# A change to a kernel

A Trainium2 kernel in raw Bass. Each change is traced through the code before it is run; then its result is given, and at the end why.

## The inputs

From the reference program:

~~~python
kernel_name = 'mk_seq_postln_d1_jaxref_r8_9b6055'
~~~

The reference program's inputs, by name, type and shape:

~~~text
L0_attn_x: float32 [8, 512, 128]
L0_attn_Wq: float32 [128, 128]
L0_attn_bq: float32 [128]
L0_attn_Wk: float32 [128, 128]
L0_attn_bk: float32 [128]
L0_attn_Wv: float32 [128, 128]
L0_attn_bv: float32 [128]
L0_attn_Wo: float32 [128, 128]
L0_attn_bo: float32 [128]
L0_attn_phase: float32 [16, 3]
L0_attn_threshold: float32 []
L0_attn_temperature: float32 []
L0_ffn_wg: float32 [8, 128]
L0_ffn_bg: float32 [8]
L0_ffn_Wgate: float32 [8, 512, 128]
L0_ffn_Wup: float32 [8, 512, 128]
L0_ffn_Wdown: float32 [8, 128, 512]
~~~

## The kernel

This version passes the check below. Parts that the changes do not touch are left out, as marked.

~~~python
import math
from contextlib import ExitStack
import numpy as np
import concourse.bass as bass
from concourse import mybir
F32 = mybir.dt.float32
BF16 = mybir.dt.bfloat16
F16 = mybir.dt.float16
I32 = mybir.dt.int32
U32 = mybir.dt.uint32
ALU = mybir.AluOpType
ACT = mybir.ActivationFunctionType
AX = mybir.AxisListType
P = 128
B, L, H = 8, 512, 128
T = B * L
NH, HD = 16, 8
NE, HID = 8, 512
NT = T // P
QB = 4
NU = NH * (B // QB)
KC = L // P
UC = QB * L
ROWS = 6 * HD
MROW = 64
NF = 5
QK_LOADS = 7 * 16
RING = 4
ET = 2 * T // P + NE
# ... lines 30 to 36 stand in the diff
TPMS = 0.3
TWO_PI = 2.0 * math.pi
# ... lines 39 to 45 stand in the diff
    eng.wait_ge(sem, value)
def wait_alone(eng, turn, sem, value):
    wait(eng, sem, value)
    if not isinstance(value, int):
        eng.sem_inc(turn, 1)
def build(nc, a, out):
    ctx = ExitStack()
    with ctx:
# ... lines 54 to 64 left out
        y_dram = dram("expert_rows", (2 * T + ET * P, H))
        arena = sb("arena", [P, 16384])
        probs = [arena[:, 2048 * i:2048 * (i + 1)] for i in range(KC)]
# ... lines 68 to 70 left out
        qkr = [arena[:, 3072 + 1024 * i:4096 + 1024 * i].rearrange("p (s t) -> p s t", s=2) for i in range(2)]
        parts = [arena[:, 5120 + 1536 * i:6656 + 1536 * i].bitcast(BF16).rearrange(
            "p (n s t) -> p n s t", n=3, s=2) for i in range(2)]
        tok_tiles = lambda ap: ap.rearrange("p (t c) -> p t c", c=H)
        x1 = tok_tiles(arena[:, 0:NT * H])
        oT = [arena[:, 4096 + 512 * i:4608 + 512 * i] for i in range(2)]
        aT = [arena[:, 5120 + 512 * i:5632 + 512 * i] for i in range(2)]
# ... lines 78 to 98 stand in the diff
        lg, mx, asg, psel = (table(k).rearrange("p (t e) -> p t e", e=NE) for k in range(4))
        oh = [table(4 + k).rearrange("p (t e) -> p t e", e=NE) for k in range(2)]
        inc, exc, posn = (table(6 + k).rearrange("p (e t) -> p e t", e=NE) for k in range(3))
        ix = table(9).bitcast(U32).rearrange("p (t e) -> p t e", e=NE)
        zer = table(10)
        cmp = spare[:, 11 * 256:11 * 256 + ET * NE].rearrange("p (t e) -> p t e", e=NE)
        xs = [spare[:, 3400 + H * i:3400 + H * (i + 1)] for i in range(XR)]
        v_cur = [sb(f"v_cur{i}", [P, NT, HD + 1]) for i in range(2)]
        mask = [sb(f"mask{i}", [P, KC, L]) for i in range(2)]
        sg = [mask[0][:, i, :] for i in range(2)]
        sel = mask[0][:, 0:2, :].rearrange("p k (b c) -> p (k b) c", c=P)
        hh = [mask[0][:, 2 + i, :] for i in range(2)]
        stats = mask[1][:, 2, 0:NT * 6].rearrange("p (t c) -> p t c", c=6)
# ... lines 112 to 117 stand in the diff
        xT = [[e_buf[1][:, 0, P * i + 64 * n:P * i + 64 * (n + 1)].bitcast(F16) for n in range(2)] for i in range(2)]
        fac = [sb(f"fac{i}", [NF, 2, 8, 64]) for i in range(2)]
        o_sb = [sb(f"o_sb{i}", [P, L]) for i in range(2)]
        xbo = sb("xbo", [P, NT, H])
        wgate = sb("wgate", [P, NE * HID])
        xb = [wgate[:, b * L:(b + 1) * L] for b in range(B)]
# ... lines 124 to 130 stand in the diff
        ang = sb("ang", [P, 3, 64])
        rnd = sb("rnd", [P, 3, 64])
        aby = sb("aby", [P, 3, 64])
# ... lines 134 to 137 left out
        bias = sb("bias", [P, 5])
        cpack = sb("cpack", [P, C_COLS])
        ident, tri = cpack[:, 0:P], cpack[:, P:2 * P]
        pos = cpack[:, 2 * P:2 * P + 5 * 64].rearrange("p (k t) -> p k t", k=5)
        iota8, iotat = cpack[:, C_COLS - ET - NE:C_COLS - ET], cpack[:, C_COLS - ET:C_COLS]
        ipack = sb("ipack", [P, 3 + 2 + NE])
        ph, bqk, wr = ipack[:, 0:3], ipack[:, 3:5], ipack[:, 5:5 + NE]
        rows = sb("rows", [P, 2 * H + NE + 2])
        bvb, bob, bgb, tt = rows[:, 0:H], rows[:, H:2 * H], rows[:, 2 * H:2 * H + NE], rows[:, 2 * H + NE:]
        bias2 = sb("bias2", [P, 1])
        neg_max = sb("neg_max", [P, RING, 16])
        m_parts = sb("m_parts", [16, RING, 2, P], BF16)
        sd = sb("sd", [P, NT])
        rstd = sb("rstd", [P, NT])
# ... lines 152 to 163 left out
        edp = sb("edp", [P, NT])
        banks = [ctx.enter_context(nc.psum_tensor(f"bank{i}", [P, 1024], F32)) for i in range(4)]
        st = [banks[0], banks[1]]
        sm = [banks[2][:, 0:512], banks[2][:, 512:1024]]
        pv = banks[3][:, 0:512]
        misc = banks[3][:, 512:1024]
        names = """consts_loaded weights_loaded expert_w_loaded trig_ready sincos_ready
        factors_ready proj_ready v_ready evac_done v_used split_step split_done xbo_ready
        st_ready exp_done sm_ready sm_done mt_ready mt_used msub
        val_ready val_used clamp_done ln_done sub_done mask_ready
# ... lines 174 to 187 stand in the diff
            with eng.Fori(first + 1, last - (1 if peel_last else 0)) as g:
                body(g)
            if peel_last:
                body(last - 1)
        @block.sync
        def _(sp):
            sp.dma_start(xb[0], a["xT"][:, 0:L]).then_inc(s2["x_loaded"][0], 16)
            for t, n in ((ipack, "ipack"), (cpack, "cpack")):
                sp.dma_start(t[:], a[n]).then_inc(S["consts_loaded"], 16)
            for b in range(2, B, 2):
                sp.dma_start(xb[b], a["xT"][:, b * L:(b + 1) * L]).then_inc(s2["x_loaded"][b], 16)
# ... lines 199 to 202 left out
            def load_fac(slot_, hv):
                for s, dr in ((0, f_dram), (1, g_dram)):
                    sp.dma_start(fac[slot_][:, s], dr[bass.ds(hv * 8, 8)].rearrange("c f t -> f c t")
                                 ).then_inc(s2["fac_loaded"][slot_], 16)
            def load_qk(r, head, q):
                at = 0
                for n in (3, 2, 1):
                    rows = slice(at * HD, (at + n) * HD)
                    sp.dma_start(qs[r][rows, :], qk_dram[3 - n, 0, bass.ds(head * HD, HD), q * UC:(q + 1) * UC]
                                 .unsqueeze(0).broadcast_to([n, HD, UC])).then_inc(s2["qk_loaded"][r], 16)
                    sp.dma_start(ks[r][rows, :], qk_dram[0:n, 1, bass.ds(head * HD, HD), q * UC:(q + 1) * UC]
                                 ).then_inc(s2["qk_loaded"][r], 16)
                    at += n
                sp.dma_start(qs[r][MROW:MROW + 2, :], ks[r][MROW + 2:MROW + 4, :]).then_inc(s2["qk_loaded"][r], 16)
            def store_max(r):
                for n in range(2):
                    sp.dma_start(qs[r][MROW + n:MROW + n + 1, :], m_parts[:, r, n, :]
                                 ).then_inc(s2["m_loaded"][r], 16)
            def store_o(par, head, q):
                for b in range(QB):
                    c = (q * QB + b) * L
                    sp.dma_start(o_dram[bass.ds(head, 1), :, c:c + L], o_sb[par][32 * b:32 * b + HD + 1, :]
                                 ).then_inc(s2["o_stored"][par], 16)
            def store_parts(b):
                sp.wait_ge(S["split_done"], b + 1)
                sp.dma_start(qk_dram[:, :, :, b * L:(b + 1) * L].rearrange("n s p t -> p n s t"),
                             parts[b % 2]).then_inc(s2["parts_stored"][b % 2], 16)
            load_fac(0, 0)
            load_fac(1, 1)
            sp.wait_ge(S["zeroed"], 2)
            for q in range(2):
                for b in range(4 * q, 4 * q + 4):
                    store_parts(b)
                for i in range(2):
                    sp.wait_ge(s2["parts_stored"][i], 16 * 2 * (q + 1))
# ... lines 238 to 241 left out
            def attend(g):
                peeled = isinstance(g, int)
                for r in range(4):
                    u = 4 * g + r
                    lastg = peeled and g == NU // 4 - 1
                    if not (lastg and r == 3):
                        wait_alone(sp, S["sp_turn"], S["mt_used"], u + 2)
# ... lines 249 to 256 left out
                    if not (peeled and u == 0):
                        wait_alone(sp, S["sp_turn"], S["pv_evac"], u)
                        store_o((r + 1) % 2, 2 * g + (r - 1) // 2, (r + 1) % 2)
                    hf = 2 * g + r // 2 + 2
                    if r % 2 == 0 and not (peeled and g == NU // 4 - 1):
                        wait_alone(sp, S["sp_turn"], S["val_ready"], 4 * hf - 4)
                        load_fac((r // 2) % 2, hf)
                    if not lastg:
# ... lines 265 to 278 stand in the diff
                    wait_alone(sp, S["sp_turn"], S["aT_ready"], 2 * g + i - 1)
# ... lines 280 to 302 stand in the diff
            def project(b):
                i = b % 2
                pe.wait_ge(s2["x_loaded"][b], 16)
                wait(pe, S["evac_done"], b - 1)
                for s in range(2):
                    last = mm(st[i][:, s * L:(s + 1) * L], wqkvo[:, s, :], xb[b], start=True, stop=True)
                last.then_inc(S["proj_ready"], 1)
                wait(pe, S["v_used"], b - 1)
# ... lines 311 to 314 left out
            def s_chunk(r, b, c, k):
                pe.wait_ge(S["sm_done"], k - 1) if not (isinstance(k, int) and k < 2) else None
                mm(sm[c % 2], qs[r][:, b * L + c * P:b * L + (c + 1) * P], ks[r][:, b * L:(b + 1) * L],
                   start=True, stop=True).then_inc(S["sm_ready"], 1)
            def turn_max(r, u):
                pe.wait_ge(S["sm_done"], 16 * (u + 1))
                nc.tensor.transpose(misc[0:16, 0:P], neg_max[:, r, :], ident).then_inc(S["mt_ready"], 1)
# ... lines 322 to 326 left out
            for b in range(B):
                project(b)
                if b in (3, 5, 7):
                    for v in range(b - 3, b - 1):
                        if v % 4 == 0:
                            pe.wait_ge(s2["fac_loaded"][v // 4], 32)
                        wait(pe, S["val_used"], v)
                        mask_arg(v // 4, v % 4)
            pe.wait_ge(S["evac_done"], B)
            pe.wait_ge(S["v_used"], B)
            for u in range(2):
                pe.wait_ge(s2["qk_loaded"][u], QK_LOADS)
# ... lines 339 to 343 left out
            def sums(par, kc, n, u):
                pe.wait_ge(S["pool_mul"], n + 1)
                pe.wait_ge(S["dve_mul"], n + 1)
                if kc == 0:
                    wait(pe, S["pv_evac"], u)
                hpar, q = par
# ... lines 350 to 353 left out
            def attend(g):
                peeled = isinstance(g, int)
                for r in range(4):
# ... lines 357 to 359 left out
                    for kc in range(KC):
                        n = 4 * u + kc
                        if kc == 0:
                            pe.wait_ge(s2["m_loaded"][r], 32 * (g + 1))
                            if not last_s:
                                pe.wait_ge(s2["qk_loaded"][r2], QK_LOADS * (g + (1 if r < 2 else 2)))
                        for half in range(2):
                            wait(pe, S["exp_done"], 2 * n + half - 1)
# ... lines 368 to 375 left out
                        if kc == 0 and not (peeled and u == NU - 1):
                            wait(pe, S["val_used"], 6 + 2 * u) if not (peeled and u > NU - 4) else None
                            turn_max((r + 1) % 4, u + 1)
                        if kc in (1, 2) and not (peeled and u + 3 >= NU):
                            if kc == 1:
                                pe.wait_ge(S["mt_used"], u + 2)
                                hv = (r + 3) // 2
                                pe.wait_ge(s2["fac_loaded"][hv % 2], 32 * (g + 1 + hv // 2))
# ... lines 384 to 388 left out
                        if not (peeled and n < 2):
                            pn = (kc + 2) % 4
                            pr = r if kc >= 2 else r - 1
                            if pn == 0 and pr % 2 == 0:
                                pe.wait_ge(S["v_cur_ready"], 2 * g + (pr // 2) + 1)
# ... lines 394 to 396 left out
            loop(pe, 0, NU // 4, attend, True)
            for n in (NU * KC - 2, NU * KC - 1):
                sums((1, 1), n % 4, n, NU - 1)
            pe.wait_ge(S["consts_loaded"], 48)
            pe.wait_ge(S["rden_ready"], 1)
            pe.wait_ge(S["sel_loaded"], 16)
# ... lines 403 to 408 stand in the diff
                if b + 1 < B:
                    spread(b + 1)
                pe.wait_ge(S["aT_ready"], b + 1)
                wait(pe, S["resid_ready"], b - 1)
                for c in range(4):
# ... lines 414 to 443 stand in the diff
            def turn_x(r, i, g):
                pe.wait_ge(s2["xs_loaded"][r], 16 * (g + 1))
                wait(pe, S["xlo_ready"], i)
                nc.tensor.transpose(xtp, xs[r], ident).then_inc(S["xT_ready"], 1)
            def expert_of(i):
                return pe.value_load(te[0:1, bass.ds(i, 1)], min_val=0, max_val=(NE - 1) * HID)
            def gate_up(r, i, e):
                pe.wait_ge(S["xlo_ready"], i + 1)
                wait(pe, S["h_ready"], i - 1)
# ... lines 453 to 459 left out
            def down(r, i, e):
                pe.wait_ge(S["h_ready"], i + 1)
                wait(pe, S["yo_ready"], i - 1)
# ... lines 463 to 482 left out
        def _(act):
            A = nc.scalar.activation
# ... lines 485 to 488 left out
            for b in range(1, B, 2):
                act.dma_start(xb[b], a["xT"][:, b * L:(b + 1) * L]).then_inc(s2["x_loaded"][b], 16)
            act.wait_ge(S["trig_ready"], 1)
            A(sn[:], ang[:], ACT.Sin)
            A(cs[:], aby[:], ACT.Sin, bias=bias[:, 0:1], scale=-1.0).then_inc(S["sincos_ready"], 1)
            nc.scalar.preload_act_table_set("natural_log_exp_and_others")
            def project(b):
                i = b % 2
                act.wait_ge(S["proj_ready"], b + 1)
                wait(act, s2["parts_stored"][i], 16 * (b // 2))
# ... lines 499 to 507 left out
            def mask_ln(w, par):
                act.wait_ge(S["clamp_done"], w + 1)
                wait(act, S["mask_ready"], w)
                A(l_buf[:], e_buf[par][:], ACT.Ln, bias=bias[:, 4:5], scale=1e-6)
                A(e_buf[par][:], e_buf[par][:], ACT.Ln, bias=bias[:, 1:2]).then_inc(S["ln_done"], 1)
            def mask_fin(w, hpar, pair):
                act.wait_ge(S["sub_done"], w + 1)
                A(mask[hpar][:, 2 * pair:2 * pair + 2, :], l_buf[:], ACT.Exp, scale=TPMS).then_inc(S["mask_ready"], 1)
            def take_v(head, par):
                nc.scalar.copy(v_cur[par][:], v_all[:, head]).then_inc(S["v_cur_ready"], 1)
# ... lines 518 to 529 left out
            act.wait_ge(S["v_used"], B)
            nc.scalar.copy(v_cur[0][:], v_all[:, 0]).then_inc(S["v_cur_ready"], 1)
            act.wait_ge(S["split_done"], B)
            for i in range(2):
                act.wait_ge(s2["parts_stored"][i], 16 * 4)
            def attend(g):
                peeled = isinstance(g, int)
                for r in range(4):
                    u = 4 * g + r
                    for kc in range(KC):
                        n = 4 * u + kc
                        wait(act, S["pv_step"], n - 3)
# ... lines 542 to 553 left out
                        if kc == 2 and not (peeled and u + 2 >= NU):
                            if True:
                                hv = (r + 2) // 2
                                wait(act, S["pool_mul"], 8 * (2 * g + hv - 1))
                                wait(act, S["dve_mul"], 8 * (2 * g + hv - 1))
                                mask_fin(u + 2, hv % 2, r % 2)
                        if kc == 3 and r % 2 and not (peeled and u == NU - 1):
                            wait(act, S["pv_step"], 8 * (2 * g + r // 2))
                            take_v(2 * g + r // 2 + 1, (r // 2 + 1) % 2)
            def copy_sums(u, par, g, r):
                act.wait_ge(S["pv_step"], 4 * (u + 1))
                wait(act, s2["o_stored"][par], 64 * (2 * g + (0 if r == 0 else (r - 1) // 2)) if r else 64 * (2 * g - 1))
                nc.scalar.copy(o_sb[par][:], pv).then_inc(S["pv_evac"], 1)
            loop(act, 0, NU // 4, attend, True)
            act.wait_ge(S["pv_step"], NU * KC)
            act.wait_ge(s2["o_stored"][1], 64 * (NU // 2 - 1))
            nc.scalar.copy(o_sb[1][:], pv).then_inc(S["pv_evac"], 1)
            act.wait_ge(S["expert_w_loaded"], 48)
# ... lines 572 to 582 stand in the diff
            def x_high(r, i):
                act.wait_ge(S["xT_ready"], i + 1)
                wait(act, S["gu_ready"], i - 1)
# ... lines 586 to 592 stand in the diff
                for r in range(XR):
                    i = XR * g + r
                    if not (peeled and i + 1 >= ET):
                        x_high((r + 1) % XR, i + 1)
                    act.wait_ge(S["gu_ready"], i + 1)
                    wait(act, S["h_ready"], i - 1)
                    A(sg[r % 2], banks[r % 2][:, 0:512], ACT.Silu, scale=1.0 / (SX * SW)
                      ).then_inc(S["silu_done"], 1)
                    if not (peeled and i < 1):
# ... lines 602 to 609 stand in the diff
                nc.gpsimd.memset(arena[:, 8192 + 1024 * i:8192 + 1024 * (i + 1)], 0.0)
                last = nc.gpsimd.memset(arena[:, 12288 + 1024 * i:12288 + 1024 * (i + 1)], 0.0)
            last.then_inc(S["zeroed"], 1)
            pool.wait_ge(S["zeroed"], 1)
            for i in range(RING):
                last = nc.gpsimd.memset(ks[i][MROW:MROW + 2, :], 1.0)
            last.then_inc(S["zeroed"], 1)
            pool.wait_ge(S["zeroed"], 2)
            pool.wait_ge(S["consts_loaded"], 48)
            for b in range(B):
                pool.wait_ge(S["p1_ready"], b + 1)
                nc.gpsimd.tensor_tensor(parts[b % 2][:, 2], qkr[b % 2], parts[b % 2][:, 1], ALU.subtract
# ... lines 622 to 636 stand in the diff
                nc.gpsimd.tensor_tensor(xbb, xbb, bob.unsqueeze(1).broadcast_to([P, 4, H]), ALU.add
                                        ).then_inc(S["xbo_ready"], 1)
            for w, wt in enumerate((wgate, wup)):
                pool.wait_ge(S["w_scaled"], w + 1)
                nc.gpsimd.tensor_tensor(wpart[w][1], wt[:], wpart[w][0], ALU.subtract).then_inc(S["w_split"], 1)
            def gather(r, i):
                wait_alone(pool, S["pool_turn"], S["meta_ready"], i + 1)
                wait_alone(pool, S["pool_turn"], S["xT_ready"], i - XR + 1)
# ... lines 645 to 650 stand in the diff
            def expert(g):
                peeled = isinstance(g, int)
                for r in range(XR):
                    i = XR * g + r
                    if not (peeled and i + AHEAD >= ET):
                        gather((r + AHEAD) % XR, i + AHEAD)
                    wait_alone(pool, S["pool_turn"], S["yo_ready"], i + 1)
                    nc.gpsimd.indirect_dma_start(
# ... lines 659 to 664 stand in the diff
            chain = [0]
            def link(ins):
                chain[0] += 1
                ins.then_inc(S["dlink"], 1)
                dve.wait_ge(S["dlink"], chain[0])
            V.memset(bias[:, 0:1], math.pi / 2)
            V.memset(bias[:, 1:2], 1.0)
# ... lines 672 to 675 left out
            V.memset(pv, 0.0).then_inc(S["pv_init"], 1)
# ... lines 677 to 704 left out
            V.tensor_tensor(gq[:, 4, :], cs[:, 2, :], cs[:, 0, :], ALU.mult).then_inc(S["factors_ready"], 1)
            def project(b):
                i = b % 2
                dve.wait_ge(S["v_ready"], b + 1)
                V.tensor_tensor(
# ... lines 710 to 712 left out
                    ALU.add).then_inc(S["v_used"], 1)
                dve.wait_ge(S["evac_done"], b + 1)
                wait(dve, S["split_done"], b - 1)
                V.tensor_tensor(qkr[i], qkf[i], parts[i][:, 0], ALU.subtract).then_inc(S["split_step"], 1)
# ... lines 717 to 722 left out
            def split_max(r, u):
                dve.wait_ge(S["mt_ready"], u + 1)
                V.tensor_copy(m_parts[:, r, 0, :], misc[0:16, 0:P]).then_inc(S["msub"], 1)
# ... lines 726 to 728 left out
            def clamp(w, par):
                dve.wait_ge(S["val_used"], 2 * w + 2)
                V.tensor_scalar(e_buf[par][:], e_buf[par][:], 1e18, None, ALU.min).then_inc(S["clamp_done"], 1)
            def difference(w, par):
                dve.wait_ge(S["ln_done"], w + 1)
                V.tensor_tensor(l_buf[:], l_buf[:], e_buf[par][:], ALU.subtract).then_inc(S["sub_done"], 1)
            for b in range(B):
                project(b)
                if b in (3, 5, 7):
                    clamp((b - 3) // 2, (b - 3) // 2 % 2)
                if b in (4, 6):
                    difference((b - 4) // 2, (b - 4) // 2)
# ... lines 741 to 751 stand in the diff
                peeled = isinstance(g, int)
                for r in range(4):
                    u = 4 * g + r
                    for kc in range(KC):
                        n = 4 * u + kc
                        if kc == 0 and not (peeled and u == NU - 1):
                            split_max((r + 1) % 4, u + 1)
                        if not (peeled and u >= NU - 2):
                            for c in range(2):
                                row_max((r + 2) % 4, 4 * kc + c, 16 * (u + 2) + 4 * kc + c)
# ... lines 762 to 768 stand in the diff
                        if kc == 1 and not (peeled and u + 2 >= NU):
                            difference(u + 2, r % 2)
# ... lines 771 to 777 stand in the diff
                V.tensor_tensor(x1[:, 4 * b:4 * b + 4, :], st[b % 2][:, L:2 * L].rearrange("p (c d) -> p c d", c=4),
                                xbo[:, 4 * b:4 * b + 4, :], ALU.add).then_inc(S["resid_ready"], 1)
# ... lines 780 to 785 stand in the diff
                i = b % 2
                dve.wait_ge(s2["oT_loaded"][i], 16 * (b // 2 + 1))
                dve.wait_ge(S["bc_ready"], b + 1)
                wait(dve, S["y_ready"], b - 1)
# ... lines 790 to 816 stand in the diff
                                       ixf[:, :, s].unsqueeze(2).broadcast_to([P, NT, NE]), ALU.is_equal)
            link(last)
            V.tensor_tensor(asg, oh[0], oh[1], ALU.add).then_inc(S["count_ready"], 1)
            dve.wait_ge(S["slots_ready"], 1)
            before = misc[:, 0:256].rearrange("p (e t) -> p e t", e=NE)
            total = misc[:, 256:512]
            link(V.tensor_tensor_scan(inc.rearrange("p e t -> p (e t)"), zer, total, 0.0, ALU.add, ALU.add))
# ... lines 824 to 838 left out
            link(V.tensor_scalar(edp[:], edl[:], 1.0, None, ALU.add))
            link(V.reciprocal(gatew[:, 0:NT], edp[:]))
            V.tensor_tensor(gatew[:, NT:2 * NT], gatew[:, 0:NT], edl[:], ALU.mult)
            link(V.tensor_copy(pos_i, slotf[:].rearrange("p s t -> p (s t)")))
            V.tensor_scalar(pos_m, pos_i, P - 1, None, ALU.bitwise_and)
            link(V.tensor_scalar(pos_d, pos_i, 7, None, ALU.arith_shift_right))
# ... lines 845 to 866 stand in the diff
            link(V.tensor_tensor(src, src, tef[:], ALU.add))
            link(V.tensor_tensor(dst, dst, tef[:], ALU.add))
            link(V.tensor_scalar(src, src, -1.0, 0.0, ALU.add, ALU.max))
# ... lines 870 to 877 stand in the diff
                                       ).then_inc(S["xlo_ready"], 1)
            def h_mul(r, i):
                dve.wait_ge(S["silu_done"], i + 1)
                wait(dve, S["yt_ready"], i - 1)
                V.scalar_tensor_tensor(hh[r % 2], banks[r % 2][:, 512:1024], 1.0 / (SX * SW), sg[r % 2],
                                       ALU.mult, ALU.mult).then_inc(S["h_ready"], 1)
# ... lines 884 to 886 left out
            def expert(g):
                peeled = isinstance(g, int)
                for r in range(XR):
                    i = XR * g + r
                    if not (peeled and i + AHEAD >= ET):
                        take_meta((r + AHEAD) % XR, i + AHEAD, g + (1 if r + AHEAD >= XR else 0))
                    if not (peeled and i + 1 >= ET):
# ... lines 894 to 918 stand in the diff
    p = (np.arange(L, dtype=f) / f(L) * f(TWO_PI)).astype(f).reshape(8, 64)
    half = p * f(0.5)
    pos = np.stack([p, p, half, np.cos(half.astype(np.float64)).astype(f), np.sin(half.astype(np.float64)).astype(f)], 1)
    pos = np.tile(pos, (NH, 1, 1))
    sel = np.zeros((P, B, P), f)
    for h in range(NH):
        for b in range(B):
# ... lines 926 to 928 left out
    return {
# ... lines 930 to 940 left out
        "c_route": c(np.concatenate([np.tile(np.arange(P, dtype=f), (P, 1)), empty, tok + 1, tok + T + 1], 1)),
# ... lines 942 to 956 left out
~~~

## The check

Each version is built for the chip and then run in the instruction-level simulator with its race detector on. The run must end, and the outputs must be finite and agree with the reference within bounds. A version can fail by a data race, a semaphore race, a deadlock, NaN or inf, wrong values, a read of memory that it has not written, or a refusal by the build. The simulator fills memory that was never written with NaN and refuses most reads of bytes that still belong to an earlier tile.

## Change 1, to the kernel above

~~~diff
--- before.py
+++ after.py
@@ -30,7 +30,8 @@
 XR = 8
 AHEAD = 4
 EW = (NE - 1) * HID + P
-OH = 7
+OG = 8
+YT = 4
 SX, SW = 256.0, 64.0
 C_COLS = 2 * P + 5 * 64 + NE + ET
 EPS = 1e-5
@@ -39,7 +40,8 @@
 C1 = 6.28125
 C2 = TWO_PI - C1
 MAGIC = 1.5 * 2.0 ** 23
-POOL_B = 3
+def pool_b(g, u):
+    return 1 if isinstance(g, int) and u >= NU - 2 else 3
 def wait(eng, sem, value):
     if isinstance(value, int) and value <= 0:
         return
@@ -78,21 +80,17 @@
         x1T = [arena[:, 6144 + 512 * i:6656 + 512 * i] for i in range(2)]
         wpart = [[arena[:, 7168 + 2048 * (2 * w + n):7168 + 2048 * (2 * w + n + 1)].bitcast(F16) for n in range(2)]
                  for w in range(2)]
-        at_j = [arena[:, 4096 + 272 * i:4096 + 272 * i + P] for i in range(OH)]
-        at_i = [arena[:, 4096 + 272 * i + P:4096 + 272 * i + P + 2 * ET] for i in range(OH)]
         RC = 15360
         rconst = arena[:, RC:RC + P + ET + 2 * NT]
         iota_p, spare_row = rconst[:, 0:P], rconst[:, P:P + ET]
         dest1 = rconst[:, P + ET:]
         RC += P + ET + 2 * NT
         meta_idx = arena[:, RC:RC + 2 * ET].rearrange("p (t c) -> p t c", c=2)
-        meta_w = arena[:, RC + 2 * ET:RC + 3 * ET]
-        RC += 3 * ET
+        RC += 2 * ET
         place, tile_of, gatew = (arena[:, RC + 2 * NT * k:RC + 2 * NT * (k + 1)] for k in range(3))
         pos_i, pos_m, pos_d = (arena[:, RC + 2 * NT * k:RC + 2 * NT * (k + 1)].bitcast(I32) for k in range(3, 6))
         RC += 12 * NT
         idx = [arena[:, RC + 2 * i:RC + 2 * i + 2].bitcast(I32) for i in range(XR)]
-        gw = [arena[:, RC + 2 * XR + i:RC + 2 * XR + i + 1] for i in range(XR)]
         v_all = sb("v_all", [P, NH, NT, HD + 1])
         spare = v_all[:].rearrange("p h t d -> p (h t d)")
         table = lambda k: spare[:, 256 * k:256 * (k + 1)]
@@ -112,6 +110,9 @@
         mv = mask[1][:, 2, NT * 6:NT * 8].rearrange("p (t c) -> p t c", c=2)
         e_buf = [sb(f"e_buf{i}", [P, 2, L]) for i in range(2)]
         l_buf = sb("l_buf", [P, 2, L])
+        at_j = [arena[:, 4096 + 1024 * i:5120 + 1024 * i].rearrange("p (m j) -> p m j", m=OG) for i in range(2)]
+        at_i = [part[:, 0:OG * ET].rearrange("p (m i) -> p m i", m=OG)
+                for part in (arena[:, 6144:7168], e_buf[0][:].rearrange("p i t -> p (i t)"))]
         den, rden = e_buf[0][:, 0, :], e_buf[0][:, 1, :]
         l_flat = l_buf[:].rearrange("p i t -> p (i t)")
         yo = [l_flat[:, P * i:P * (i + 1)] for i in range(XR)]
@@ -124,7 +125,7 @@
         wup = sb("wup", [P, NE * HID])
         wdown = sb("wdown", [P, NE * HID])
         z_all = tok_tiles(wgate[:])
-        yg = [[tok_tiles(wup[:, 2048 * i + 1024 * s:2048 * i + 1024 * (s + 1)]) for s in range(2)] for i in range(2)]
+        yg = [[tok_tiles(wup[:, YT * H * (2 * i + s):YT * H * (2 * i + s + 1)]) for s in range(2)] for i in range(4)]
         wqkvo = sb("wqkvo", [P, 4, H])
         bqs = sb("bqs", [P, 1])
         tmp1 = sb("tmp1", [P, 4])
@@ -174,14 +175,15 @@
         v_cur_ready pv_step pv_evac pool_mul dve_mul pv_init x_tok_loaded p1_ready sp_turn pool_turn sel_loaded
         den_loaded rden_ready bc_ready aT_ready y_ready resid_ready stats_done mv_done sd_ready
         x1_ready x1_stored x1t_ready x1t_copied logit_ready edelta_ready rw_ready count_ready slots_ready
-        tiles_ready dlink zeroed
-        route_loaded w_scaled w_split onehot_ready table_step meta_ready
+        tiles_ready top_ready dlink zeroed
+        route_loaded w_scaled w_split norm_ready place_ready row_ready table_step y1_ready meta_ready
         xT_ready xhi_ready xlo_ready gu_ready silu_done h_ready yt_ready yo_ready
         z_ready z_stats sd2_ready out_ready stored f_stored """.split()
         S = {n: sem(n) for n in names}
         s2 = {n: [sem(f"{n}{i}") for i in range(k)] for n, k in
               (("x_loaded", B), ("parts_stored", 2), ("qk_loaded", 4), ("m_loaded", 4), ("fac_loaded", 2),
-               ("o_stored", 2), ("oT_loaded", 2), ("xs_loaded", XR), ("yg_loaded", 2), ("y_scattered", XR))}
+               ("o_stored", 2), ("oT_loaded", 2), ("xs_loaded", XR), ("yg_loaded", 4), ("y_scattered", XR))}
+        shift = edp
         block = ctx.enter_context(nc.Block())
         def loop(eng, first, last, body, peel_last):
             body(first)
@@ -265,14 +267,13 @@
                         wait_alone(sp, S["sp_turn"], S["st_ready"], 8 * (u + 1))
                         load_qk(r, 2 * (g + 1) + r // 2, r % 2)
             loop(sp, 0, NU // 4, attend, True)
+            sp.wait_ge(S["pool_mul"], NU * KC - 2 * KC)
+            sp.wait_ge(S["dve_mul"], NU * KC - 2 * KC)
+            sp.dma_start(sel, a["c_sel"]).then_inc(S["sel_loaded"], 16)
             sp.wait_ge(S["pv_evac"], NU)
             store_o((NU - 1) % 2, NH - 1, 1)
             for i in range(2):
                 sp.wait_ge(s2["o_stored"][i], 64 * NU // 2)
-            sp.wait_ge(S["pool_mul"], NU * KC)
-            sp.wait_ge(S["dve_mul"], NU * KC)
-            sp.dma_start(sel, a["c_sel"]).then_inc(S["sel_loaded"], 16)
-            sp.dma_start(rconst, a["c_route"]).then_inc(S["route_loaded"], 16)
             sp.dma_start(den, o_dram[:, HD, :].rearrange("h (b t) -> h b t", b=B)).then_inc(S["den_loaded"], 16)
             def load_oT(g):
                 for i in range(2):
@@ -280,23 +281,24 @@
                     sp.dma_start(oT[i], o_dram[:, 0:HD, bass.ds((2 * g + i) * L, L)]
                                  ).then_inc(s2["oT_loaded"][i], 16)
             loop(sp, 0, 4, load_oT, False)
+            sp.dma_start(rconst, a["c_route"]).then_inc(S["route_loaded"], 16)
             for b in range(0, B, 2):
                 sp.wait_ge(S["x1_ready"], 4 * b + 8)
                 sp.dma_start(x1_dram[b * L:(b + 2) * L, :].rearrange("(t p) c -> p t c", p=P),
                              x1[:, 4 * b:4 * b + 8, :]).then_inc(S["x1_stored"], 16)
             for r in range(XR):
                 sp.wait_ge(s2["y_scattered"][r], 16 * (ET // XR))
-            for k in range(4):
-                if k >= 2:
-                    wait_alone(sp, S["sp_turn"], S["z_ready"], k - 1)
+            for k in range(NT // YT):
+                wait(sp, S["z_ready"], k - 3)
                 for s in range(2):
-                    sp.dma_start(yg[k % 2][s], y_dram[s * T + k * 1024:s * T + (k + 1) * 1024, :].rearrange(
-                        "(t p) c -> p t c", p=P)).then_inc(s2["yg_loaded"][k % 2], 16)
-            for k in range(4):
-                wait_alone(sp, S["sp_turn"], S["out_ready"], k + 1)
-                sp.dma_start(out[k * 1024:(k + 1) * 1024, :].rearrange("(t p) c -> p t c", p=P),
-                             z_all[:, 8 * k:8 * k + 8, :]).then_inc(S["stored"], 16)
-            sp.wait_ge(S["stored"], 64)
+                    at = s * T + k * YT * P
+                    sp.dma_start(yg[k % 4][s], y_dram[at:at + YT * P, :].rearrange("(t p) c -> p t c", p=P)
+                                 ).then_inc(s2["yg_loaded"][k % 4], 16)
+            for k in range(NT // YT):
+                sp.wait_ge(S["out_ready"], YT * (k + 1))
+                sp.dma_start(out[k * YT * P:(k + 1) * YT * P, :].rearrange("(t p) c -> p t c", p=P),
+                             z_all[:, YT * k:YT * (k + 1), :]).then_inc(S["stored"], 16)
+            sp.wait_ge(S["stored"], 16 * (NT // YT))
         @block.tensor
         def _(pe):
             mm = nc.tensor.matmul
@@ -403,6 +405,21 @@
             def spread(b):
                 wait(pe, S["aT_ready"], b - 1)
                 mm(st[b % 2][:, 0:L], sel[:, b, :], rden, start=True, stop=True).then_inc(S["bc_ready"], 1)
+            def turn_x1(b):
+                pe.wait_ge(S["x1_ready"], 4 * (b + 1))
+                wait(pe, S["x1t_copied"], b - 1)
+                for c in range(4):
+                    last = nc.tensor.transpose(sm[b % 2][:, c * P:(c + 1) * P], x1[:, 4 * b + c, :], ident)
+                last.then_inc(S["x1t_ready"], 1)
+            def logits(k):
+                turn_x1(2 * k)
+                turn_x1(2 * k + 1)
+                for b in (2 * k, 2 * k + 1):
+                    pe.wait_ge(S["x1t_copied"], b + 1)
+                    for t in range(4 * b, 4 * b + 4):
+                        last = mm(pv[:, t * NE:(t + 1) * NE], x1T[b % 2][:, (t % 4) * P:(t % 4 + 1) * P], wr,
+                                  start=True, stop=True)
+                last.then_inc(S["logit_ready"], 1)
             spread(0)
             for b in range(B):
                 i = b % 2
@@ -414,30 +431,20 @@
                     last = mm(st[i][:, L + c * P:L + (c + 1) * P], aT[i][:, c * P:(c + 1) * P], wqkvo[:, 3, :],
                               start=True, stop=True)
                 last.then_inc(S["y_ready"], 1)
-            def turn_x1(b):
-                pe.wait_ge(S["x1_ready"], 4 * (b + 1))
-                wait(pe, S["x1t_copied"], b - 1)
-                for c in range(4):
-                    last = nc.tensor.transpose(sm[b % 2][:, c * P:(c + 1) * P], x1[:, 4 * b + c, :], ident)
-                last.then_inc(S["x1t_ready"], 1)
-            turn_x1(0)
-            for b in range(B):
-                if b + 1 < B:
-                    turn_x1(b + 1)
-                pe.wait_ge(S["x1t_copied"], b + 1)
-                for c in range(4):
-                    t = 4 * b + c
-                    last = mm(pv[:, t * NE:(t + 1) * NE], x1T[b % 2][:, c * P:(c + 1) * P], wr,
-                              start=True, stop=True)
-            last.then_inc(S["logit_ready"], 1)
+                if b in (3, 5, 7):
+                    logits((b - 3) // 2)
+            logits(3)
             pe.wait_ge(S["count_ready"], 1)
             av = asg.rearrange("p t e -> p e t")
             mm(misc[:, 0:256], tri, av, start=True, stop=True)
             mm(misc[:, 256:512], ones[:], av, start=True, stop=True).then_inc(S["slots_ready"], 1)
-            for m in range(2 * NT):
-                pe.wait_ge(S["onehot_ready"], m + 1)
-                mm(sm[1][:, 0:2 * ET], at_j[m % OH], at_i[m % OH], start=(m == 0), stop=(m == 2 * NT - 1)
-                   ).then_inc(S["table_step"], 1)
+            for k in range(2 * NT // OG):
+                pe.wait_ge(S["place_ready"], k + 1)
+                pe.wait_ge(S["row_ready"], k + 1)
+                for m in range(OG):
+                    last = mm(sm[1][:, 0:ET], at_j[k % 2][:, m, :], at_i[k % 2][:, m, :],
+                              start=(k + m == 0), stop=(k * OG + m == 2 * NT - 1))
+                last.then_inc(S["table_step"], 1)
             xtp, yp = banks[2][:, 0:P], banks[3]
             pe.wait_ge(S["tiles_ready"], 1)
             pe.wait_ge(S["w_split"], 2)
@@ -572,11 +579,17 @@
             for w, wt in enumerate((wgate, wup)):
                 nc.scalar.mul(wpart[w][0], wt[:], SW)
                 nc.scalar.mul(wt[:], wt[:], SW).then_inc(S["w_scaled"], 1)
-            act.wait_ge(S["mv_done"], 1)
-            A(sd[:], mv[:, :, 1], ACT.Sqrt, bias=bias2[:]).then_inc(S["sd_ready"], 1)
-            for b in range(B):
-                act.wait_ge(S["x1t_ready"], b + 1)
-                nc.scalar.copy(x1T[b % 2], sm[b % 2]).then_inc(S["x1t_copied"], 1)
+            for k in range(4):
+                tiles = slice(8 * k, 8 * k + 8)
+                act.wait_ge(S["mv_done"], k + 1)
+                A(sd[:, tiles], mv[:, tiles, 1], ACT.Sqrt, bias=bias2[:]).then_inc(S["sd_ready"], 1)
+                act.wait_ge(S["norm_ready"], k + 1)
+                for t in range(8 * k, 8 * k + 8):
+                    A(x1[:, t, :], x1[:, t, :], ACT.Identity, bias=shift[:, t:t + 1], scale=rstd[:, t:t + 1]
+                      ).then_inc(S["x1_ready"], 1)
+                for b in (2 * k, 2 * k + 1):
+                    act.wait_ge(S["x1t_ready"], b + 1)
+                    nc.scalar.copy(x1T[b % 2], sm[b % 2]).then_inc(S["x1t_copied"], 1)
             act.wait_ge(S["rw_ready"], 1)
             A(edl[:], dlt[:], ACT.Exp).then_inc(S["edelta_ready"], 1)
             yp = banks[3]
@@ -586,7 +599,7 @@
                 nc.scalar.mul(xT[r % 2][0], banks[2][:, 0:P], SX).then_inc(S["xhi_ready"], 1)
             def y_copy(r, i):
                 act.wait_ge(S["yt_ready"], i + 1)
-                nc.scalar.mul(yo[r], yp[:, 512 * (r % 2):512 * (r % 2) + H], gw[r]).then_inc(S["yo_ready"], 1)
+                nc.scalar.copy(yo[r], yp[:, 512 * (r % 2):512 * (r % 2) + H]).then_inc(S["yo_ready"], 1)
             x_high(0, 0)
             def expert(g):
                 peeled = isinstance(g, int)
@@ -602,8 +615,14 @@
                         y_copy((r - 1) % XR, i - 1)
             loop(act, 0, ET // XR, expert, True)
             y_copy(XR - 1, ET - 1)
-            act.wait_ge(S["z_stats"], 1)
-            A(sd[:], mv[:, :, 1], ACT.Sqrt, bias=bias2[:]).then_inc(S["sd2_ready"], 1)
+            for k in range(NT // YT):
+                tiles = slice(YT * k, YT * (k + 1))
+                act.wait_ge(S["z_stats"], k + 1)
+                A(sd[:, tiles], mv[:, tiles, 1], ACT.Sqrt, bias=bias2[:]).then_inc(S["sd2_ready"], 1)
+                act.wait_ge(S["norm_ready"], 4 + k + 1)
+                for t in range(YT * k, YT * (k + 1)):
+                    A(z_all[:, t, :], z_all[:, t, :], ACT.Identity, bias=shift[:, t:t + 1], scale=rstd[:, t:t + 1]
+                      ).then_inc(S["out_ready"], 1)
         @block.gpsimd
         def _(pool):
             for i in range(RING):
@@ -622,15 +641,16 @@
                                         ).then_inc(S["split_done"], 1)
             def attend(g):
                 for r in range(4):
+                    k = pool_b(g, 4 * g + r)
                     for kc in range(KC):
                         n = 4 * (4 * g + r) + kc
                         pool.wait_ge(S["exp_done"], 2 * n + 2)
                         pool.wait_ge(S["mask_ready"], 2 * (2 * g + r // 2) + kc // 2 + 1)
-                        pb = probs[kc][:, 0:POOL_B * L].rearrange("p (b t) -> p b t", b=POOL_B)
+                        pb = probs[kc][:, 0:k * L].rearrange("p (b t) -> p b t", b=k)
                         nc.gpsimd.tensor_tensor(
-                            pb, pb, mask[r // 2][:, kc, :].unsqueeze(1).broadcast_to([P, POOL_B, L]), ALU.mult
+                            pb, pb, mask[r // 2][:, kc, :].unsqueeze(1).broadcast_to([P, k, L]), ALU.mult
                         ).then_inc(S["pool_mul"], 1)
-            loop(pool, 0, NU // 4, attend, False)
+            loop(pool, 0, NU // 4, attend, True)
             pool.wait_ge(S["x_tok_loaded"], 16)
             for b in range(B):
                 xbb = xbo[:, 4 * b:4 * b + 4, :]
@@ -645,6 +665,13 @@
                 nc.gpsimd.indirect_dma_start(
                     xs[r], None, x1_dram, bass.IndirectOffsetOnAxis(ap=idx[r][:, 0:1].bitcast(U32), axis=0)
                 ).then_inc(s2["xs_loaded"][r], 16)
+            pool.wait_ge(S["route_loaded"], 16)
+            for k in range(2 * NT // OG):
+                pool.wait_ge(S["place_ready"], k + 1)
+                nc.gpsimd.tensor_tensor(
+                    at_i[k % 2], at_i[k % 2],
+                    dest1[:, OG * k:OG * (k + 1)].unsqueeze(2).broadcast_to([P, OG, ET]), ALU.mult
+                ).then_inc(S["row_ready"], 1)
             pool.wait_ge(S["x1_stored"], 16 * B // 2)
             for i in range(AHEAD):
                 gather(i, i)
@@ -659,6 +686,12 @@
                         y_dram, bass.IndirectOffsetOnAxis(ap=idx[r][:, 1:2].bitcast(U32), axis=0),
                         yo[r], None).then_inc(s2["y_scattered"][r], 16)
             loop(pool, 0, ET // XR, expert, True)
+            for k in range(NT // YT):
+                pool.wait_ge(s2["yg_loaded"][k % 4], 32 * (k // 4 + 1))
+                nc.gpsimd.tensor_tensor(
+                    yg[k % 4][1], yg[k % 4][1],
+                    gatew[:, NT + YT * k:NT + YT * (k + 1)].unsqueeze(2).broadcast_to([P, YT, H]), ALU.mult
+                ).then_inc(S["y1_ready"], 1)
         @block.vector
         def _(dve):
             V = nc.vector
@@ -741,11 +774,11 @@
             for k in range(32):
                 row_max(k // 16, k % 16, k)
             split_max(0, 0)
-            def apply_mask(kc, n, hpar, mr):
+            def apply_mask(kc, n, hpar, mr, pb_):
                 dve.wait_ge(S["exp_done"], 2 * n + 2)
                 dve.wait_ge(S["mask_ready"], mr)
-                k = QB - POOL_B
-                pb = probs[kc][:, POOL_B * L:QB * L].rearrange("p (b t) -> p b t", b=k)
+                k = QB - pb_
+                pb = probs[kc][:, pb_ * L:QB * L].rearrange("p (b t) -> p b t", b=k)
                 V.tensor_tensor(pb, pb, mask[hpar][:, kc, :].unsqueeze(1).broadcast_to([P, k, L]), ALU.mult
                                 ).then_inc(S["dve_mul"], 1)
             def attend(g):
@@ -762,7 +795,7 @@
                         if not (peeled and n == 0):
                             pr = r if kc else r - 1
                             apply_mask((kc + 3) % 4, n - 1, (pr // 2) % 2,
-                                       2 * (2 * g + pr // 2) + ((kc + 3) % 4) // 2 + 1)
+                                       2 * (2 * g + pr // 2) + ((kc + 3) % 4) // 2 + 1, pool_b(g, 4 * g + pr))
                         if not (peeled and u >= NU - 2):
                             for c in range(2, 4):
                                 row_max((r + 2) % 4, 4 * kc + c, 16 * (u + 2) + 4 * kc + c)
@@ -771,7 +804,7 @@
                         if kc == 3 and not (peeled and u + 3 >= NU):
                             clamp(u + 3, (r + 1) % 2)
             loop(dve, 0, NU // 4, attend, True)
-            apply_mask(3, NU * KC - 1, 1, 2 * NH)
+            apply_mask(3, NU * KC - 1, 1, 2 * NH, pool_b(NU // 4 - 1, NU - 1))
             def residual(b):
                 dve.wait_ge(S["y_ready"], b + 1)
                 dve.wait_ge(S["xbo_ready"], b + 1)
@@ -780,6 +813,27 @@
                 dve.wait_ge(S["resid_ready"], b + 1)
                 for t in range(4 * b, 4 * b + 4):
                     V.bn_stats(stats[:, t, :], x1[:, t, :]).then_inc(S["stats_done"], 1)
+            def moments(k, n, ready):
+                for t in range(n * k, n * (k + 1)):
+                    last = V.bn_aggr(mv[:, t, :], stats[:, t, :])
+                last.then_inc(S[ready], 1)
+            def norm(k, n, ready):
+                tiles = slice(n * k, n * (k + 1))
+                dve.wait_ge(S[ready], k + 1)
+                link(V.reciprocal(rstd[:, tiles], sd[:, tiles]))
+                V.scalar_tensor_tensor(shift[:, tiles], mv[:, tiles, 0], -1.0, rstd[:, tiles], ALU.mult, ALU.mult
+                                       ).then_inc(S["norm_ready"], 1)
+            def top2(k):
+                tiles = slice(8 * k, 8 * k + 8)
+                dve.wait_ge(S["logit_ready"], k + 1)
+                link(V.tensor_tensor(lg[:, tiles], pv[:, 64 * k:64 * (k + 1)].rearrange("p (t e) -> p t e", e=NE),
+                                     bgb.unsqueeze(1).broadcast_to([P, 8, NE]), ALU.add))
+                for t in range(8 * k, 8 * k + 8):
+                    last = V.max(mx[:, t, :], lg[:, t, :])
+                link(last)
+                for t in range(8 * k, 8 * k + 8):
+                    last = V.max_index(ix[:, t, :], mx[:, t, :], lg[:, t, :])
+                last.then_inc(S["top_ready"], 1)
             dve.wait_ge(S["den_loaded"], 16)
             V.reciprocal(rden, den).then_inc(S["rden_ready"], 1)
             for b in range(B):
@@ -790,27 +844,21 @@
                 V.tensor_tensor(aT[i], st[i][:, 0:L], oT[i], ALU.mult).then_inc(S["aT_ready"], 1)
                 if b:
                     residual(b - 1)
+                if b in (2, 4, 6):
+                    dve.wait_ge(S["stats_done"], 4 * b)
+                    moments(b // 2 - 1, 8, "mv_done")
+                if b in (3, 5, 7):
+                    norm((b - 3) // 2, 8, "sd_ready")
             residual(B - 1)
             dve.wait_ge(S["stats_done"], NT)
-            for t in range(NT):
-                last = V.bn_aggr(mv[:, t, :], stats[:, t, :])
-            last.then_inc(S["mv_done"], 1)
-            dve.wait_ge(S["sd_ready"], 1)
-            link(V.reciprocal(rstd[:], sd[:]))
-            for t in range(NT):
-                V.tensor_scalar(x1[:, t, :], x1[:, t, :], mv[:, t, 0:1], rstd[:, t:t + 1],
-                                ALU.subtract, ALU.mult).then_inc(S["x1_ready"], 1)
+            moments(3, 8, "mv_done")
             link(V.memset(zer, 0.0))
-            dve.wait_ge(S["logit_ready"], 1)
-            link(V.tensor_tensor(lg, pv[:, 0:NT * NE].rearrange("p (t e) -> p t e", e=NE),
-                                 bgb.unsqueeze(1).broadcast_to([P, NT, NE]), ALU.add))
-            for t in range(NT):
-                last = V.max(mx[:, t, :], lg[:, t, :])
-            link(last)
+            top2(0)
+            norm(3, 8, "sd_ready")
+            for k in range(1, 4):
+                top2(k)
+            dve.wait_ge(S["top_ready"], 4)
             V.tensor_tensor(dlt[:], mx[:, :, 1], mx[:, :, 0], ALU.subtract).then_inc(S["rw_ready"], 1)
-            for t in range(NT):
-                last = V.max_index(ix[:, t, :], mx[:, t, :], lg[:, t, :])
-            link(last)
             link(V.tensor_copy(ixf[:], ix[:, :, 0:2]))
             for s in range(2):
                 last = V.tensor_tensor(oh[s], iota8.unsqueeze(1).broadcast_to([P, NT, NE]),
@@ -845,22 +893,22 @@
             V.tensor_copy(place, pos_m)
             link(V.tensor_copy(tile_of, pos_d))
             dve.wait_ge(S["route_loaded"], 16)
-            for m in range(2 * NT):
-                wait(dve, S["table_step"], m - OH + 1)
-                V.tensor_scalar(at_j[m % OH], iota_p, place[:, m:m + 1], None, ALU.is_equal)
-                V.tensor_scalar(at_i[m % OH][:, 0:ET], iotat, tile_of[:, m:m + 1], dest1[:, m:m + 1],
-                                ALU.is_equal, ALU.mult)
-                V.tensor_scalar(at_i[m % OH][:, ET:], iotat, tile_of[:, m:m + 1], gatew[:, m:m + 1],
-                                ALU.is_equal, ALU.mult).then_inc(S["onehot_ready"], 1)
+            for k in range(2 * NT // OG):
+                wait(dve, S["table_step"], k - 1)
+                ms = slice(OG * k, OG * (k + 1))
+                V.tensor_tensor(at_i[k % 2], iotat.unsqueeze(1).broadcast_to([P, OG, ET]),
+                                tile_of[:, ms].unsqueeze(2).broadcast_to([P, OG, ET]), ALU.is_equal)
+                V.tensor_tensor(at_j[k % 2], iota_p.unsqueeze(1).broadcast_to([P, OG, P]),
+                                place[:, ms].unsqueeze(2).broadcast_to([P, OG, P]), ALU.is_equal
+                                ).then_inc(S["place_ready"], 1)
             link(V.tensor_tensor(cmp, iotat.unsqueeze(2).broadcast_to([P, ET, NE]),
                                  cumt[:].unsqueeze(1).broadcast_to([P, ET, NE]), ALU.is_ge))
             link(V.tensor_reduce(tef[:], cmp, AX.X, ALU.add))
             link(V.tensor_scalar(tef[:], tef[:], float(NE - 1), float(HID), ALU.min, ALU.mult))
             V.tensor_copy(te[:], tef[:]).then_inc(S["tiles_ready"], 1)
-            dve.wait_ge(S["table_step"], 2 * NT)
+            dve.wait_ge(S["table_step"], 2 * NT // OG)
             dve.wait_ge(S["tiles_ready"], 1)
             src, dst = meta_idx[:, :, 0], meta_idx[:, :, 1]
-            V.tensor_copy(meta_w, sm[1][:, ET:2 * ET])
             link(V.tensor_copy(tef[:], sm[1][:, 0:ET]))
             V.tensor_scalar(src, tef[:], float(T) + 0.5, float(-T), ALU.is_ge, ALU.mult)
             link(V.scalar_tensor_tensor(dst, tef[:], 0.5, spare_row, ALU.is_lt, ALU.mult))
@@ -870,8 +918,8 @@
             link(V.tensor_scalar(dst, dst, -1.0, None, ALU.add))
             def take_meta(r, i, g):
                 wait(dve, s2["y_scattered"][r], 16 * g)
-                V.tensor_copy(idx[r], meta_idx[:, bass.ds(i, 1), :].rearrange("p t c -> p (t c)"))
-                V.tensor_copy(gw[r], meta_w[:, bass.ds(i, 1)]).then_inc(S["meta_ready"], 1)
+                V.tensor_copy(idx[r], meta_idx[:, bass.ds(i, 1), :].rearrange("p t c -> p (t c)")
+                              ).then_inc(S["meta_ready"], 1)
             def x_low(r, i):
                 dve.wait_ge(S["xhi_ready"], i + 1)
                 V.scalar_tensor_tensor(xT[r % 2][1], banks[2][:, 0:P], SX, xT[r % 2][0], ALU.mult, ALU.subtract
@@ -894,25 +942,24 @@
                         x_low((r + 1) % XR, i + 1)
                     h_mul(r, i)
             loop(dve, 0, ET // XR, expert, True)
-            for k in range(4):
-                dve.wait_ge(s2["yg_loaded"][k % 2], 32 * (k // 2 + 1))
-                zt = z_all[:, 8 * k:8 * k + 8, :]
-                link(V.tensor_tensor(zt, yg[k % 2][0], yg[k % 2][1], ALU.add))
-                V.tensor_tensor(zt, zt, x1[:, 8 * k:8 * k + 8, :], ALU.add).then_inc(S["z_ready"], 1)
+            def add_up(k):
+                zt = z_all[:, YT * k:YT * (k + 1), :]
+                gate0 = gatew[:, YT * k:YT * (k + 1)].unsqueeze(2).broadcast_to([P, YT, H])
+                dve.wait_ge(s2["yg_loaded"][k % 4], 32 * (k // 4 + 1))
+                link(V.tensor_tensor(zt, yg[k % 4][0], gate0, ALU.mult))
+                link(V.tensor_tensor(zt, zt, x1[:, YT * k:YT * (k + 1), :], ALU.add))
+                dve.wait_ge(S["y1_ready"], k + 1)
+                V.tensor_tensor(zt, zt, yg[k % 4][1], ALU.add).then_inc(S["z_ready"], 1)
                 dve.wait_ge(S["z_ready"], k + 1)
-                for t in range(8 * k, 8 * k + 8):
+                for t in range(YT * k, YT * (k + 1)):
                     last = V.bn_stats(stats[:, t, :], z_all[:, t, :])
-            link(last)
-            for t in range(NT):
-                last = V.bn_aggr(mv[:, t, :], stats[:, t, :])
-            last.then_inc(S["z_stats"], 1)
-            dve.wait_ge(S["sd2_ready"], 1)
-            link(V.reciprocal(rstd[:], sd[:]))
-            for k in range(4):
-                for t in range(8 * k, 8 * k + 8):
-                    last = V.tensor_scalar(z_all[:, t, :], z_all[:, t, :], mv[:, t, 0:1], rstd[:, t:t + 1],
-                                           ALU.subtract, ALU.mult)
-                last.then_inc(S["out_ready"], 1)
+                link(last)
+                moments(k, YT, "z_stats")
+            for k in range(NT // YT):
+                add_up(k)
+                if k:
+                    norm(k - 1, YT, "sd2_ready")
+            norm(NT // YT - 1, YT, "sd2_ready")
 def launch_arrays(x, Wq, bq, Wk, bk, Wv, bv, Wo, bo, phase, threshold, temperature, wg, bg, Wgate, Wup, Wdown):
     f = np.float32
     c = np.ascontiguousarray
~~~

### Trace

1. Hunks in order.
- `OH` gives way to `OG = 8`, `YT = 4`; `pool_b(g, u)` returns 1 for static g with u >= 30, else 3.
- `at_j` becomes 2 slots, arena 4096:6144; `at_i` uses arena 6144:7168 and `e_buf[0]`. `meta_w`, `gw` go. `yg` becomes 4 x 2 slices of 512 columns in `wup`.
- New semaphores `top_ready`, `norm_ready`, `place_ready`, `row_ready`, `y1_ready`; four `yg_loaded`; `shift = edp`.
- SP: the `sel` load moves up, waiting for count 120; the `rconst` load moves down; `yg` loads and stores go in 8 chunks.
- PE: `logits(k)` inside the b loop; table matmuls in 8 groups of 8 into `sm[1][:, 0:72]`.
- ACT: normalisation by Identity with `shift`, `rstd`, both norms; `y_copy` is a plain copy.
- Pool: `pool_b`, peeled last trip, `at_i` times `dest1`, `yg[..][1]` times `gatew`.
- DVE: `moments`, `norm`, `top2`, grouped one-hots, `add_up`.

2. `sel` load. NU = 32, KC = 4, so the wait is 128 - 8 = 120. `sel` is `mask[0][:, 0:2]`. Readers use `mask[r // 2]`, so `mask[0]` is last read at u = 29, n = 116..119, which gives count 120 on both `pool_mul` and `dve_mul`. The last writer, `mask_fin(u + 2)` for w = 28, 29, precedes those reads through `mask_ready`; w = 30, 31 has hv % 2 = 1. The count matches exactly.

3. `pool_b` agreement. g = 7 is peeled on both engines. u = 30, 31: Pool takes 1 batch, DVE 3. DVE at r = 2, kc = 0 has pr = 1, `pool_b(7, 29)` = 3, as Pool's u = 29. At g = 7, r = 0, pr = -1 gives u = 27, so 3. The tail call gives 1. In `Fori` the `isinstance` test short-circuits. The ranges tile `probs[kc]` without overlap.

4. First norm, progress. DVE at b = 2: `residual(1)`, `stats_done >= 8`, `moments(0)`; b = 3: `norm(0)` needs `sd_ready >= 1`. ACT gives it after `mv_done >= 1` and the weight scaling. PE runs `logits(0)` after `y_ready` = 4 and needs `x1_ready` 4 and 8, from ACT after `norm_ready >= 1`. DVE's b = 3 needs `bc_ready >= 4`, `y_ready >= 2`, then `y_ready >= 3`, all issued before `logits(0)`. DVE's b = 4 needs `bc_ready` 5, from `spread(4)` at the top of PE's b = 3. DVE's b = 5 needs `spread(5)`, after `logits(0)`, whose `x1t_copied` 1, 2 come from ACT's k = 0 trip. At the end DVE does `moments(3)`, `top2(0)` (`logit_ready >= 1`, long done), `norm(3)`, so `logits(3)` proceeds. No cycle forms.

5. In-place Identity on `x1` tiles 8k..8k+7. Earlier readers are `bn_stats`, ordered by `stats_done`, `mv_done`. `mv[:, tiles, 0]` read in `norm` follows `sd_ready`, which follows `mv_done`. Value: x·rstd − mean·rstd, the old formula. `rstd` is ordered by `link` then `norm_ready`. Slices per k are disjoint.

6. `turn_x1` writes `sm[b % 2]` after `x1t_copied >= b - 1`, the copy of b − 2 out of that bank. ACT's copy into `x1T[b % 2]` for b = 2 against PE's logit matmuls of b = 0: the copy waits `x1t_ready >= 3`, a transpose issued after those matmuls; the Trainium skill, "PSUM — Partial Sum Buffer", states matmuls complete in program order. Closed by that wait.

7. `pv` bank: does `top2` read while PE writes? `logits(k)` writes `pv[:, 64k:64k+64]`, all in `banks[3][:, 0:512]`, one bank, 128 partitions. The old code read once, after the single `logit_ready`. Now `top2(k)` waits only `logit_ready >= k + 1`.
- `top2(0)`: PE may be in `logits(1)` or `logits(2)`. DVE reaches `top2(0)` after `residual(7)`, which needs `y_ready >= 8`. `logits(1)` is issued before that matmul, so it is done. `logits(2)` is issued right after `y_ready` = 8 (`if b in (3, 5, 7)`). It waits `x1_ready` 20, 24 and `x1t_copied` 5, 6, which depend on `norm(2)`, run in DVE's b = 7 trip. Its matmuls into columns 128:192 have no wait on DVE, and `top2(0)`'s read of columns 0:64 waits only `logit_ready >= 1`. Nothing orders the two.
- `top2(1)` after `norm(3)`: reads 64:128 with `logit_ready >= 2`; unordered with `logits(2)` and `logits(3)`.
- `top2(2)`: reads 128:192 with `logit_ready >= 3`, while `logits(3)` writes 192:256, released by `norm(3)` only. Unordered.
- `top2(3)` waits for 4 and is safe.
PE never waits on `top_ready`; its only wait is `dve.wait_ge(S["top_ready"], 4)`. The same PSUM page warns that a different address in the same bank and quadrant still collides, and that guards go by bank. This is a TensorE write against a VectorE read of one bank with no semaphore between them.

8. `shift = edp`. DVE rewrites `edp` (`tensor_scalar(edp[:], edl[:], 1.0, ...)`) after `top2(3)`, which follows `logit_ready` 4, hence `x1_ready` 32, hence all ACT reads of `shift`. The second norm writes `edp` after the linked reciprocal that read it. Ordered both ways.

9. `rconst` load: arena from 15360, inside the attention-time region 12288:16384. It is issued after the `o_stored` waits that follow `pv_evac` = 32, so attention is over. Size: 128 + 72 + 64 + 144 + 384 + 16 = 808 columns, under 1024. `wpart` ends at 7168 + 8192 = 15360.

10. One-hot groups. `at_j` covers `oT`, `aT`; `at_i[0]` covers `x1T` (576 columns); `at_i[1]` covers `den`, part of `rden`. All readers finish before `slots_ready` or `logit_ready` 4, which DVE waited for. Slot reuse: group k waits `table_step >= k - 1`, the matmuls of group k − 2, which followed `row_ready`. Pool waits `place_ready >= k + 1`, incremented on the `at_j` write after the `at_i` write; DVE's queue is FIFO. Accumulation starts at k + m == 0 and stops at 63. DVE's final wait is 8. Pool has no PSUM operand.

11. Tail. `yg` spans 512·8 = 4096 columns, all of `wup`. Load k = 4 waits `z_ready >= 1`, after DVE's reads and Pool's `y1_ready`. `yg_loaded` counts: 32, then 64 for k >= 4; the second pair is issued only after the first was consumed. `gatew` reaches Pool through `place_ready`, issued after later links. ACT waits `norm_ready >= 4 + k + 1`, four earlier plus k + 1. ACT's Identity on `z_all` follows `bn_stats` by link, `z_stats`. `out_ready` counts tiles, 4(k + 1); `stored` ends at 128. Row t is scaled by `gatew[:, 0:NT]`, row T + t by the second half, matching `tok + 1, tok + T + 1`. DVE order `add_up(k)`, `norm(k - 1)` meets ACT's waits without a cycle.

12. Weighing. Counts, values and SBUF reuse close. The one open fault is step 7: `top2(0)` and `top2(1)` read the `pv` bank with no order against the matmuls of `logits(2)`, and `top2(1)` and `top2(2)` with none against those of `logits(3)`. The lack of order holds on every schedule; the columns are disjoint, so it shows as a bank conflict, first at `top2(0)` against `logits(2)`. The forecast is a data race on PSUM.

Verdict before the run: it fails with a data race (chance of passing: 30 in 100).

### Result

The version failed with a data race.

~~~text
PsumBankConflict: PSUM bank conflict (core 0): PE WRITE(bank3) and the earlier DVE READ(bank3) both use PSUM bank 6, partitions 0-31, and nothing orders them: the earlier instruction is DVE instruction #914 and engine PE is only synchronized with DVE instructions through #899.
Prior Instruction I-9104 : DVE TensorTensor wait:S[logit_ready]>=1 out=[dt.float32@v_all_set:[[4608, 128], [1, 64]]] in=[dt.float32@bank3_set:[[1024, 128], [1, 64]], dt.float32@rows_set+256:[[266, 128], [0, 8], [1, 8]]] op=AluOpType.add  update:S[dlink]++1
Current Instruction I-2165 :  PE Matmult wait:S[x1t_copied]>=5 out=[dt.float32@bank3_set+128:[[1024, 128], [1, 8]]] in=[dt.float32@ipack_set+5:[[13, 128], [1, 8]], dt.float32@arena_set+6144:[[16384, 128], [1, 128]]] start_tensor_calc=True stop_tensor_calc=True tile_size=(128, 128) tile_position=(0, 0) 
~~~

## Trying a fix

Step 7 found this fault. DVE #914, waiting `logit_ready` >= 1, is the read in `top2(0)`; the PE matmul waiting `x1t_copied` >= 5 and writing `bank3` + 128 opens `logits(2)`. PE is synchronised only through DVE #899. Each `pv` read must be ordered against every `logits` write.

~~~diff
--- before.py
+++ after.py
@@ -826,5 +826,5 @@
             def top2(k):
                 tiles = slice(8 * k, 8 * k + 8)
-                dve.wait_ge(S["logit_ready"], k + 1)
+                dve.wait_ge(S["logit_ready"], 4 if k else 3)
                 link(V.tensor_tensor(lg[:, tiles], pv[:, 64 * k:64 * (k + 1)].rearrange("p (t e) -> p t e", e=NE),
                                      bgb.unsqueeze(1).broadcast_to([P, 8, NE]), ALU.add))
~~~

`top2(0)` now reads after `logits(2)`, and before `norm(3)`, whose `norm_ready` releases ACT's `x1_ready` and so `logits(3)`; `link` closes the read first. The later calls wait for all four groups. No deadlock forms: `logits(2)` needs only `norm(2)`, run at b = 7, and count 4 is awaited only after `norm(3)`. The main risk is a second fault in the routing table or the tail that this one hid; their counts were retraced and close. Chance of passing: 80 in 100.

The patched version passed the check.

The run confirms the forecast: with the wait `4 if k else 3` the whole version passes, though it was not run on a chip. The patch cures the fault, since each `pv` read now has an order against each group of logit matmuls. It gives up the overlap of `top2(0)` with `logits(2)`, and that of `top2(1)` and `top2(2)` with the later groups. The pipelined norms, transposes and logit matmuls stay.

## Why change 1 failed

The rule comes from the Trainium skill, "PSUM — Partial Sum Buffer": two engines must be kept apart by bank and quadrant, even on disjoint columns. Before the change, one `logit_ready` followed all 32 logit matmuls, and the single read of `pv` came after it.

A chip would be harmed whenever the two accesses overlap in time. That page reports `PSUM_COLLISION`, status 1004, and wrong data for the reader (not run on a chip).

The trace in hindsight. Step 7 decided the case and holds. The further pairs it listed, `top2(1)` and `top2(2)` against later groups, were not reported; the patched version orders them too, by the count of 4.

Step 9 inferred the attention-time use of 12288:16384 from the memsets, with `qs` and `ks` left out. Step 11's match of gates to rows rests on left-out lines for `tok` and `slotf`. Step 10 took queue order on VectorE as completion of the `at_i` write. The patched version leaves those lines as they were, so its pass bears them out, for the simulator only.

To carry over. When one matmul phase and its single PSUM read are split into pipelined groups, check for each read which later matmuls write the same bank and quadrant, and look for what orders them: a TensorE wait, direct or through other engines, that follows the read's completion, or a read that waits for those matmuls. Disjoint columns within a bank do not separate the two engines.
